# A change to a kernel

A Trainium2 kernel in raw Bass. Each change is traced through the code before it is run; then its result is given, and at the end why.

## The inputs

From the reference program:

~~~python
kernel_name = 'mk_cond_resid_d2_seqx_r2_710a6b'
~~~

The reference program's inputs, by name, type and shape:

~~~text
x: float32 [8, 512, 512]
cond_1024: float32 [8, 512]
mask_Bx1x1xS_ff0: float32 [8, 1, 1, 512]
L0_cond_c_attn_w: float32 [512, 1536]
L0_cond_c_attn_b: float32 [1536]
L0_cond_c_proj_w: float32 [512, 512]
L0_cond_c_proj_b: float32 [512]
L0_cond_uk_w: float32 [512, 512]
L0_cond_uk_b: float32 [512]
L0_cond_uv_w: float32 [512, 512]
L0_cond_uv_b: float32 [512]
L1_cond_Wx: float32 [512, 512]
L1_cond_Wh: float32 [512, 512]
L1_cond_b: float32 [512]
~~~

## The kernel

This version passes the check below. Parts that the changes do not touch are left out, as marked.

~~~python
from contextlib import ExitStack
import concourse.bass as bass
from concourse import mybir
P = 128
Q = 32
B = 8
S = 512
D = 512
H = 16
DH = D // H
C = D // P
HC = H // C
BLOCKS = S // P
PAIRS = B // 2
TRIPS = BLOCKS * PAIRS
UNITS = 2 * H
HEADS = TRIPS * UNITS
GROUPS = HEADS // HC
STEPS = S // (BLOCKS * PAIRS)
HALF = STEPS // 2
OUTS = S // HALF
SCALE = DH ** -0.5
ROOT = DH ** 0.5
BANK = 512
GROUP = 4
FIRST = (BLOCKS - 1) * P
PROBS = 4
TURNED = 6
ROOM = 2 * HC * (P + S)
VTILES = 3
TURN_LAG = 4
PV_LAG = 10
F32 = mybir.dt.float32
F32R = mybir.dt.float32r
ALU = mybir.AluOpType
ACT = mybir.ActivationFunctionType
AX = mybir.AxisListType
WEIGHT_LOADS = 16 * 2
SETUP_LOADS = 16 * 11
LAGS = {
    "DVE": {"xsplit": 0.7, "q": 0.7, "k": 0.7, "v": 0.2, "imgscore": 0.2, "score": 0.2, "turn": 0.2, "imgprob": 0.0,
            "total": 0.5, "norm": 0.2, "attnlow": 0.9, "proj": 0.2, "step": 0.1, "hist": 0.8},
    "ACT": {"xsplit": 0.0, "q": 0.2, "k": 0.2, "score": 0.8, "turn": 0.2, "imgprob": 0.2, "imgturn": 0.2,
            "rowturn": 0.2, "norm": 0.6, "step": 0.5, "out": 0.2},
    "POOL": {"mskload": 0.9, "mskscale": 1.0, "vstore": 1.0, "out": 1.0},
    "SP": {"xload": 0.8, "vimgload": 0.9, "q": 1.3, "k": 1.3, "kqload": 1.4, "vload": 0.5},
}
DENSE_KINDS = ("vfirst", "q", "k", "v", "imgscore", "imgturn", "rowturn", "proj", "out")
def block_of(g):
    return g // PAIRS
def tile_places():
    places, counts = [], [0] * (ROOM // (HC * 2 * P))
    for group in range(GROUPS):
        first = group // (8 * PAIRS) * 8 * PAIRS
        size = HC * P * (block_of(group // 8) + 2)
        n = (group - first) % (ROOM // size)
        over = [m + 1 for m, (_, _, _, at, width) in enumerate(places)
                if at < n * size + size and n * size < at + width]
        counts[n] += 1
        places.append((max(over, default=0), n, counts[n], n * size, size))
    for n in range(len(counts)):
        mine = [m for m, place in enumerate(places) if place[1] == n]
        assert all(places[b][0] > a for a, b in zip(mine, mine[1:]))
    return places
PLACES = tile_places()
def main_order():
    out, seen, loads = [], set(), [("kqload", group, 0, 0.0) for group in range(GROUPS) if not PLACES[group][0]]
    loads += [("vload", group, 0, 0.0) for group in range(VTILES)]
    def emit(events):
        for event in events:
            out.append(event)
            seen.add(event[:3])
            for load in list(loads):
                trip, k = divmod(load[1], 8)
                if (("k", trip, k % C) if load[0] == "kqload" else ("vstore", trip, k // C)) in seen:
                    out.append(load)
                    loads.remove(load)
    def chunk(g, c):
        return [("q", g, c, 1.5), ("k", g, c, 1.5), ("imgscore", g, c, 0.5)]
    def values(g, e):
        return [("vfirst", g, e, 1.45), ("v", g, e, 1.45), ("vstore", g, e, 0.0)]
    def begin(g):
        return [("xsplit", g, k, 0.0) for k in range(2)]
    def finish(g):
        return ([("proj", g, c, 1.5) for c in range(C)] + [("xload", g + 2, 0, 0.0)] * (g + 2 < TRIPS)
                + [("finished", g, 0, 0.0)])
    emit([("xload", 0, 0, 0.0), ("xload", 1, 0, 0.0), ("mskload", 0, 0, 0.0), ("mskload", 0, 1, 0.0), ("mskscale", 0, 0, 0.0), ("mskscale", 0, 1, 0.0),
          ("vimgload", 0, 0, 0.0)] + begin(0) + chunk(0, 0) + chunk(0, 1) + chunk(0, 2))
    side, until = [], 0
    for u in range(HEADS + 2 * H):
        g, h = divmod(u, UNITS)
        block, h2 = divmod(u, H)
        if h == 0 and g < TRIPS:
            side, until = values(g, 0) + chunk(g, 3) + values(g, 1), 9
        if h == 10:
            side, until = [], UNITS - 1 if g + 1 < TRIPS else H
            if 0 < g <= TRIPS:
                side += finish(g - 1)
            if g + 1 < TRIPS:
                at = max(len(side) - 1, 0)
                side[at:at] = begin(g + 1)
                side += chunk(g + 1, 0) + chunk(g + 1, 1) + chunk(g + 1, 2)
        if h2 == 8 and 0 < block <= 2 * TRIPS:
            emit([("norm", block - 1, 0, 0.9)])
            if block < 2 * TRIPS:
                emit([("vimgload", block // 2, block % 2, 0.0)])
        if h2 == 9 and 0 < block <= 2 * TRIPS:
            emit([("attnlow", block - 1, 0, 0.0)])
            if block + 1 < 2 * TRIPS:
                emit([("mskscale", (block + 1) // 2, (block + 1) % 2, 0.0)])
        if u >= PV_LAG and (u - PV_LAG) % HC == 0 and u - PV_LAG < HEADS:
            v = (u - PV_LAG) // HC
            if v + VTILES < GROUPS:
                loads.append(("vload", v + VTILES, 0, 0.0))
            emit([("pv", v, 0, 0.1 + 0.213 * (block_of(v // 8) + 1))])
        if TURN_LAG <= u < HEADS + TURN_LAG:
            v = u - TURN_LAG
            emit([("turn", v, 0, 0.05 + 0.11 * (block_of(v // UNITS) + 1))])
        if u < HEADS:
            if u % HC == HC - 1:
                loads += [("kqload", group, 0, 0.0) for group in range(GROUPS) if PLACES[group][0] == u // HC + 1]
            emit([("score", u, 0, max(0.11, 0.053 * (block_of(g) + 1)) + 0.1)])
            if h2 == 15 and block + 2 < 2 * TRIPS:
                emit([("mskload", (block + 2) // 2, block % 2, 0.0)])
        if 0 < block <= 2 * TRIPS:
            emit({1: [("imgprob", block - 1, 0, 0.0)], 2: [("total", block - 1, 0, 0.0)],
                  4: [("imgturn", block - 1, 0, 0.15)], 5: [("rowturn", block - 1, 0, 0.5)]}.get(h2, []))
        share = sum(w for *_, w in side) / max(until + 1 - h, 1)
        while side and (g >= TRIPS or h >= until or side[0][3] == 0.0 or share > side[0][3] / 2):
            share -= side[0][3]
            emit([side.pop(0)])
    return out
def order():
    main = main_order()
    begins = {g: n for n, (kind, g, i, _) in enumerate(main) if (kind, i) == ("proj", 0)}
    ends = {g: n for n, (kind, g, i, _) in enumerate(main) if kind == "finished"}
    place = {}
    for b in range(BLOCKS - 1):
        first = ends[(b + 1) * PAIRS - 1] + 1
        for n in range(PAIRS):
            last = begins[(b + 1) * PAIRS + n]
            whole = sum(w for *_, w in main[first:last])
            done, t = 0.0, 0
            for at in range(first, last):
                done += main[at][3]
                while t < STEPS and (done >= whole * (t + 0.5) / STEPS or at + 1 == last):
                    place.setdefault(at, []).append(b * P + n * STEPS + t)
                    t += 1
            first = last
    plan = {name: [] for name in ("PE", "DVE", "ACT", "POOL", "SP")}
    clock = 0.0
    def put(kind, g, i, w):
        nonlocal clock
        plan["PE"].append((len(plan["PE"]), kind, g, i))
        clock += w
        for name, lags in LAGS.items():
            if kind in lags or (name, kind, g) == ("ACT", "xsteps", 0):
                plan[name].append((clock + lags.get(kind, 0.0), kind, g, i))
    def step(t):
        if t % GROUP == 0 and t < FIRST:
            put("xsteps", t // GROUP, 0, 0.9)
        put("step", t, 0, 1.05)
        if t % GROUP == GROUP - 1:
            put("hist", t // GROUP, 0, 0.0)
        if t >= FIRST and t // GROUP + 1 < S // GROUP:
            put("xpart", t // GROUP + 1, t % GROUP, 0.2)
        if t % HALF == 2 and t > HALF:
            put("out", t // HALF - 1, 0, 0.5)
    for at, (kind, g, i, w) in enumerate(main):
        put(kind, g, i, w)
        for t in place.get(at, []):
            step(t)
    for c in range(C):
        put("xpart", FIRST // GROUP, c, 0.2)
    for t in range(FIRST, S):
        step(t)
        clock += 0.7
    put("out", OUTS - 1, 0, 0.5)
    return {name: [event[1:] for event in sorted(plan[name], key=lambda event: event[0])] for name in plan}
def attention_recurrence(nc, x, cond, mask, w_qkv, b_qk, b_v, w_proj, b_proj, uk_w, uk_b, uv_w, uv_b,
                         w_x, w_h, b_h, ident_in, causal_in, headmask_in, out):
    ORDER = order()
    JOB, DONE, uses, turn = {}, {}, [0, 0, 0], 0
    for kind, g, i in ORDER["PE"]:
        if kind in DENSE_KINDS and kind != "v":
            n = turn % (2 if ("xsteps", 0, 0) in JOB else 3)
            JOB["v" if kind == "vfirst" else kind, g, i] = n, uses[n]
            uses[n] += 1
            turn += 1
        if kind in DENSE_KINDS and kind != "vfirst":
            DONE[kind, g, i] = len(DONE) + 1
        elif (kind, g) == ("xsteps", 0):
            JOB[kind, g, i] = 2, uses[2]
    with ExitStack() as ctx:
        def sb(name, shape, dt=F32):
            return ctx.enter_context(nc.sbuf_tensor(name, shape, dt))
        def sem(name):
            return ctx.enter_context(nc.semaphore(name))
        wqkv_hi = sb("wqkv_hi", [P, C, 3 * D], F32R)
        wqkv_lo = sb("wqkv_lo", [P, C, 3 * D], F32R)
        wproj_hi = sb("wproj_hi", [P, C, D], F32R)
        wproj_lo = sb("wproj_lo", [P, C, D], F32R)
        wx = sb("wx", [P, C, D])
        wh = sb("wh", [P, C, D])
        bqk = sb("bqk", [P, 2, C])
        bv = sb("bv", [P, D])
        bproj = sb("bproj", [P, C])
        bx = sb("bx", [P, C])
        ukb = sb("ukb", [P, C])
        ident = sb("ident", [P, P])
        causal = sb("causal", [P, P])
        xin = sb("xin", [P, 2, C, 2 * P])
        xT_hi = sb("xT_hi", [P, C, 2 * P], F32R)
        xT_lo = sb("xT_lo", [P, C, 2 * P], F32R)
        qs_hi = sb("qs_hi", [P, 2, 2 * P], F32R)
        qs_lo = sb("qs_lo", [P, 2, 2 * P], F32R)
        ks_hi = sb("ks_hi", [P, 2, 2 * P], F32R)
        ks_lo = sb("ks_lo", [P, 2, 2 * P], F32R)
        kq_tiles = sb("kq", [P, ROOM], F32R)
        vbuf = sb("vbuf", [P, 2 * D + VTILES * BLOCKS * P])
        msk = sb("msk", [P, 2, S])
        kimg = sb("kimg", [P, C, B, HC])
        kimgx = sb("kimgx", [P, C, B, 2 * HC], F32R)
        vimg = sb("vimg", [H, D])
# ... lines 225 to 237 left out
        spread = sb("spread", [P, 2, D])
        x1 = sb("x1", [P, C, 2 * P * PAIRS])
        pre = sb("pre", [P, C, Q])
        states = sb("states", [P, 4 * (P + 1) + 4])
# ... lines 242 to 244 left out
        dense = [ctx.enter_context(nc.psum_tensor(f"dense{i}", [P, BANK], F32)) for i in range(2)]
        scores = [ctx.enter_context(nc.psum_tensor(f"scores{i}", [P, BANK], F32)) for i in range(2)]
        turned = [ctx.enter_context(nc.psum_tensor(f"turned{i}", [P, BANK], F32)) for i in range(2)]
        pv = ctx.enter_context(nc.psum_tensor("pv", [P, BANK], F32))
        rec = ctx.enter_context(nc.psum_tensor("rec", [P, BANK], F32))
# ... lines 250 to 266 left out
        raw_qkv = [x1_flat[:, W2 * i:W2 * (i + 1)] for i in range(5)]
        raw_qkv += [probs[:].rearrange("p a n -> p (a n)")[:, 0:W2], x1T[:].rearrange("p f t -> p (f t)")[:, 0:W2],
                    msk[:].rearrange("p e n -> p (e n)")[:, 0:W2]]
        imgTx = rbc.rearrange("p f (b h) -> p f b h", b=B)
        pre_all = pre[:].rearrange("p f q -> p (f q)")
        bxrows = kimg[:].rearrange("p c b j -> p (c b j)")
        diagonal = states[:, 1:1 + GROUP * (P + 1)].rearrange("p (s n) -> p s n", s=GROUP)[:, :, 0:P].rearrange(
            "p s (f b z) -> p f b s z", f=C, b=B)[:, :, :, :, 0]
        kq_dram = nc.dram_tensor("kq_dram", [3, PAIRS, P, C, 2, P + S], F32, kind="Internal").ap()
        v_dram = nc.dram_tensor("v_dram", [B, S, D], F32, kind="Internal").ap()
        vimg_dram = nc.dram_tensor("vimg_dram", [B, H, D], F32, kind="Internal").ap()
        weights_loaded = sem("weights_loaded")
        qkv_loaded = [sem(f"qkv_loaded{i}") for i in range(2 * C)]
        proj_loaded = sem("proj_loaded")
        bv_loaded = sem("bv_loaded")
        high_ready = sem("high_ready")
        low_ready = sem("low_ready")
        setup_loaded = sem("setup_loaded")
        setup_turned = sem("setup_turned")
        setup_copied = sem("setup_copied")
        setup_product = sem("setup_product")
        zeroed = sem("zeroed")
        image_ready = sem("image_ready")
        kimg_ready = sem("kimg_ready")
        x_loaded = [[sem(f"x_loaded{i}_{k}") for k in range(2)] for i in range(2)]
        msk_loaded = [sem(f"msk_loaded{e}") for e in range(2)]
        vimg_loaded = sem("vimg_loaded")
        vimg_stored = sem("vimg_stored")
        mask_scaled = sem("mask_scaled")
        mask_ready = sem("mask_ready")
        q_high = sem("q_high")
        k_high = sem("k_high")
        q_stored = [sem(f"q_stored{i}") for i in range(2)]
        k_stored = [sem(f"k_stored{i}") for i in range(2)]
        tile_loaded = [sem(f"tile_loaded{i}") for i in range(1 + max(place[1] for place in PLACES))]
        v_stored = [sem(f"v_stored{e}") for e in range(2)]
        v_loaded = [sem(f"v_loaded{i}") for i in range(VTILES)]
        dense_ready = sem("dense_ready")
        dense_copied = [sem(f"dense_copied{i}") for i in range(3)]
        scores_ready = sem("scores_ready")
        shifted_ready = sem("shifted_ready")
        probs_ready = sem("probs_ready")
        turned_ready = sem("turned_ready")
        turned_copied = [sem(f"turned_copied{i}") for i in range(2)]
        pv_done = sem("pv_done")
        dimg_ready = sem("dimg_ready")
        pimg_ready = sem("pimg_ready")
        total_ready = sem("total_ready")
        recip_ready = sem("recip_ready")
        rinv_ready = sem("rinv_ready")
        attn_summed = sem("attn_summed")
        attn_ready = sem("attn_ready")
        attn_high = sem("attn_high")
        attn_split = sem("attn_split")
        xT_high = sem("xT_high")
        xT_low = sem("xT_low")
        rec_ready = sem("rec_ready")
        bx_spread = sem("bx_spread")
        bx_turned = sem("bx_turned")
        bias_set = sem("bias_set")
        bank_marked = sem("bank_marked")
        hist_kept = sem("hist_kept")
        pre_ready = sem("pre_ready")
        h_ready = sem("h_ready")
        out_stored = sem("out_stored")
        def folded(ap):
            return ap.rearrange("p (j f c) -> p f j c", j=C, f=C)
        def bank(kind, g, i):
            return banks[JOB[kind, g, i][0]]
        def copied(kind, g, i):
            return dense_copied[JOB[kind, g, i][0]]
        def wait_bank(eng, kind, g, i):
            n, before = JOB[kind, g, i]
            if before:
                eng.wait_ge(dense_copied[n], before)
        def wait_dense(eng, kind, g, i):
            eng.wait_ge(dense_ready, DONE[kind, g, i])
        def wait_copied(eng, kind, g, i):
            n, before = JOB[kind, g, i]
            eng.wait_ge(dense_copied[n], before + 1)
        def heads_tile(group):
            _, _, _, at, size = PLACES[group]
            return kq_tiles[:, at:at + size].rearrange("p (j n) -> p j n", j=HC)
        def rec_bank(k):
            return scores[0] if k >= FIRST // GROUP and k % 2 == 0 else rec
        def state_tile(t):
            s = t % GROUP
            at = P * s if s < GROUP - 1 else P * s + GROUP
            return states[:, at:at + P].rearrange("p (f q) -> p f q", f=C)
        def state_cells(t):
            return state_tile(t).rearrange("p f (b z) -> p f b z", z=GROUP)[:, :, :, (t + 1) % GROUP]
        def x1_cells(g, f, e):
            p, r = divmod(g, PAIRS)
            if p % 2 == 0:
                return x1[:, f, :].rearrange("p (m b s) -> p b m s", b=B, s=GROUP)[:, 2 * r + e]
            return x1[:, f, :].rearrange("p (b s m) -> p b m s", b=B, s=GROUP)[:, 2 * r + e]
        def x1_group(k):
            b, m = divmod(k, P // GROUP)
            if b % 2 == 0:
                return x1[:, :, B * GROUP * m:B * GROUP * (m + 1)]
            return x1[:].rearrange("p f (n m) -> p f n m", m=P // GROUP)[:, :, :, m]
        def split_product(out, hi, lo, moving_hi, moving_lo, first, last):
            pe = nc.tensor
            pe.matmul(out, hi, moving_hi, start=first, stop=False)
            pe.matmul(out, hi, moving_lo, start=False, stop=False)
            return pe.matmul(out, lo, moving_hi, start=False, stop=last)
        def halves(e):
            return [(slice(None), slice(C // 2 * k, C // 2 * (k + 1)), slice(P * e, P * e + P)) for k in range(2)]
        block = ctx.enter_context(nc.Block())
        @block.sync
        def _(sp):
            for tile, a in ((ident[:], ident_in), (cond_sb, cond), (ukb[:], uk_b), (headmask, headmask_in),
                            (bv[:], uv_b.rearrange("(a n) -> a n", a=1).broadcast_to([P, D])),
                            (bqk[:], b_qk), (bproj[:], b_proj), (bx[:], b_h), (causal[:], causal_in),
                            (uk_raw, uk_w), (uv_raw, uv_w)):
                sp.dma_start(tile, a).then_inc(setup_loaded, 16)
            for i in range(2 * C):
                f, half = divmod(i, 2)
                sp.dma_start(raw_qkv[i], w_qkv[:, f, W2 * half:W2 * (half + 1)]).then_inc(qkv_loaded[i], 16)
            sp.wait_ge(setup_turned, 2 * C)
            for c in range(C):
                sp.dma_start(raw_proj[c], w_proj[:, c, :]).then_inc(proj_loaded, 16)
            for kind, g, i in ORDER["SP"]:
                p, r = divmod(g, PAIRS)
                if kind == "xload":
                    if g > 1:
                        wait_copied(sp, "proj", g - 2, C - 2)
                        wait_copied(sp, "proj", g - 2, C - 1)
                    for k in range(2):
                        sp.dma_start(xin[:, g % 2, 2 * k:2 * k + 2, :], x[g, :, 2 * k:2 * k + 2, :]
                                     ).then_inc(x_loaded[g % 2][k], 16)
                elif kind == "vimgload":
                    if (g, i) == (0, 0):
                        sp.wait_ge(vimg_stored, 16)
                    else:
                        sp.wait_ge(attn_summed, 2 * g + i)
                    sp.dma_start(vimg[:], vimg_dram[2 * r + i, :, :]).then_inc(vimg_loaded, 16)
                elif kind in ("q", "k"):
                    wait_copied(sp, kind, g, i)
                    if kind == "q":
                        parts, at, stored = (qs_hi, qs_hi, qs_lo), 0, q_stored
                    else:
                        parts, at, stored = (ks_hi, ks_lo, ks_hi), P * (p + 1), k_stored
                    for part, src in enumerate(parts):
                        sp.dma_start(kq_dram[part, r, :, i, :, at:at + P],
                                     src[:, i % 2, :].bitcast(F32).rearrange("p (e t) -> p e t", e=2)
                                     ).then_inc(stored[i % 2], 16)
                elif kind == "kqload":
                    trip, k = divmod(g, 8)
                    p, r = divmod(trip, PAIRS)
                    e, c = divmod(k, C)
                    sp.wait_ge(q_stored[c % 2], 48 * (2 * trip + c // 2 + 1))
                    sp.wait_ge(k_stored[c % 2], 48 * (2 * trip + c // 2 + 1))
                    after, n, *_ = PLACES[g]
                    if after:
                        sp.wait_ge(scores_ready, HC * after)
                    for part in range(3):
                        sp.dma_start(heads_tile(g)[Q * part:Q * part + Q].bitcast(F32),
                                     kq_dram[part, r, :, c, e, 0:P + P * (p + 1)]
                                     .rearrange("(j d) t -> d j t", d=Q)).then_inc(tile_loaded[n], 16)
                elif kind == "vload":
                    trip, k = divmod(g, 8)
                    p, r = divmod(trip, PAIRS)
                    e, c = divmod(k, C)
                    sp.wait_ge(v_stored[e], 16 * (trip + 1))
                    if g >= VTILES:
                        sp.wait_ge(pv_done, g - VTILES + 1)
                    sp.dma_start(vtile[g % VTILES][:, 0:p + 1, :],
                                 v_dram[2 * r + e, 0:P * (p + 1), P * c:P * c + P]
                                 .rearrange("(n q) d -> q n d", q=P)).then_inc(v_loaded[g % VTILES], 16)
        @block.gpsimd
        def _(pool):
            pool.wait_ge(image_ready, 2)
            pool.dma_start(vimg_dram.rearrange("b h d -> (b h) d"), vimg_heads).then_inc(vimg_stored, 16)
            pool.dma_start(bv[:], b_v.rearrange("(a n) -> a n", a=1).broadcast_to([P, D])).then_inc(bv_loaded, 16)
            for tile, w in ((wx, w_x), (wh, w_h)):
                pool.dma_start(tile[:], w).then_inc(weights_loaded, 16)
            pool.wait_ge(setup_loaded, SETUP_LOADS)
            for kind, g, i in ORDER["POOL"]:
                p, r = divmod(g, PAIRS)
                if kind == "mskload":
                    if g == 0:
                        pool.wait_ge(low_ready, 2 * C)
                    else:
                        pool.wait_ge(shifted_ready, UNITS * (g - 1) + H * (i + 1))
                    pool.dma_start(msk[:, i, 0:P * (p + 1)], mask[2 * r + i, 0, 0:1, 0:P * (p + 1)]
                                   .broadcast_to([P, P * (p + 1)])).then_inc(msk_loaded[i], 16)
                elif kind == "mskscale":
                    pool.wait_ge(msk_loaded[i], 16 * (g + 1))
                    pool.tensor_scalar(msk[:, i, 0:P * (p + 1)], msk[:, i, 0:P * (p + 1)], ROOT, None,
                                       ALU.mult).then_inc(mask_scaled, 1)
                    pool.wait_ge(mask_scaled, 2 * g + i + 1)
                    pool.tensor_tensor(msk[:, i, P * p:P * (p + 1)], msk[:, i, P * p:P * (p + 1)],
                                       causal[:], ALU.add).then_inc(mask_ready, 1)
# ... lines 461 to 467 left out
            for e in range(2):
                pool.wait_ge(v_stored[e], 16 * TRIPS)
            pool.wait_ge(vimg_stored, 16)
        @block.scalar
        def _(act):
# ... lines 473 to 480 left out
            def set_bias(k):
                if k == FIRST // GROUP:
                    act.wait_ge(shifted_ready, HEADS)
                act.copy(rec_bank(k)[:, 0:P], bxrows).then_inc(bias_set, 1)
            act.wait_ge(bx_turned, 1)
            for kind, g, i in ORDER["ACT"]:
                p, r = divmod(g, PAIRS)
                if kind == "xsplit":
                    act.wait_ge(x_loaded[g % 2][i], 16 * (g // 2 + 1))
# ... lines 490 to 492 left out
                elif kind in ("q", "k"):
                    wait_dense(act, kind, g, i)
                    n = 2 * g + i // 2
                    if kind == "q":
                        hi, t, stored, high = qs_hi, 0, q_stored, q_high
                        if g or i > 1:
                            wait_dense(act, "imgscore", *((g, i - 2) if i > 1 else (g - 1, i + 2)))
                    else:
                        hi, t, stored, high = ks_hi, 1, k_stored, k_high
                    if n:
# ... lines 503 to 505 left out
                elif kind == "score":
                    trip, u = divmod(g, UNITS)
                    n = P * (block_of(trip) + 1)
                    e, h = divmod(u, H)
                    act.wait_ge(shifted_ready, g + 1)
                    act.activation(probs[:, g % PROBS, 0:n], probs[:, g % PROBS, 0:n], ACT.Exp, scale=-1.0,
                                   bias=nmax[:, e, h:h + 1], accum_out=rowsum[:, e, h:h + 1]).then_inc(probs_ready, 1)
                elif kind == "turn" and g % 2:
                    n = P * (block_of(g // UNITS) + 1)
                    act.wait_ge(turned_ready, g + 1)
                    if g >= TURNED:
# ... lines 517 to 530 left out
                elif kind == "norm":
                    for k, mine in enumerate(halves(g % 2)):
                        act.wait_ge(attn_ready, 2 * g + k + 1)
                        act.copy(attnT_hi[mine], x1T[mine]).then_inc(attn_high, 1)
                elif kind == "xsteps":
                    act.wait_ge(bank_marked, 1)
                    set_bias(0)
# ... lines 538 to 543 left out
                elif kind == "step":
                    k, s = divmod(g, GROUP)
                    act.wait_ge(pre_ready, g + 1)
                    if s == GROUP - 1 and g < FIRST:
                        set_bias(k + 1)
                    if s == 0 and k:
                        act.wait_ge(hist_kept, k)
                    act.activation(state_cells(g), pre[:].rearrange("p f (b z) -> p f b z", z=GROUP)[:, :, :, s],
                                   ACT.Tanh).then_inc(h_ready, 1)
                    if s == GROUP - 1 and FIRST - 1 <= g < S - 1 - GROUP:
                        set_bias(k + 2)
        @block.vector
        def _(dve):
            def split_qkv(i):
                f, half = divmod(i, 2)
                part = slice(W2 * half, W2 * (half + 1))
                dve.wait_ge(high_ready, i + 1)
                dve.tensor_tensor(wqkv_lo[:, f, part], raw_qkv[i], wqkv_hi[:, f, part].bitcast(F32), ALU.subtract
                                  ).then_inc(low_ready, 1)
# ... lines 563 to 582 left out
            dve.wait_ge(kimg_ready, HC)
            dve.tensor_scalar(kimg[:], kimg[:], -SCALE, None, ALU.mult).then_inc(kimg_ready, 1)
            dve.wait_ge(kimg_ready, HC + 1)
            dve.tensor_copy(kimgx[:, :, :, 0:HC], kimg[:]).then_inc(kimg_ready, 1)
# ... lines 587 to 604 left out
            for kind, g, i in ORDER["DVE"]:
                p, r = divmod(g, PAIRS)
                if kind == "xsplit":
                    half = slice(2 * i, 2 * i + 2)
# ... lines 609 to 611 left out
                elif kind in ("q", "k"):
                    high, hi, lo, t = (q_high, qs_hi, qs_lo, 0) if kind == "q" else (k_high, ks_hi, ks_lo, 1)
                    dve.wait_ge(high, C * g + i + 1)
                    dve.scalar_tensor_tensor(out=lo[:, i % 2, :], in0=bank(kind, g, i)[:, 0:2 * P],
                                             scalar=bqk[:, t, i:i + 1], in1=hi[:, i % 2, :].bitcast(F32),
                                             op0=ALU.add, op1=ALU.subtract).then_inc(copied(kind, g, i), 1)
                elif kind == "v":
                    wait_dense(dve, kind, g, i)
                    if g == 0:
                        dve.wait_ge(bv_loaded, 16)
                    else:
                        dve.wait_ge(v_stored[i], 16 * g)
                    dve.tensor_tensor(vnew[:, i, :], bank(kind, g, i)[:, :], bv[:], ALU.add
# ... lines 625 to 630 left out
                elif kind == "score":
                    trip, u = divmod(g, UNITS)
                    n = P * (block_of(trip) + 1)
                    e, h = divmod(u, H)
                    dve.wait_ge(scores_ready, g + 1)
                    if g >= PROBS:
                        dve.wait_ge(turned_ready, g - PROBS + 1)
# ... lines 638 to 641 left out
                    dve.tensor_tensor_reduce(out=probs[:, g % PROBS, 0:n], in0=scores[g % 2][:, 0:n],
                                             in1=msk[:, e, 0:n], scale=-SCALE, scalar=nimg[:, trip % 2, e, h:h + 1],
                                             op0=ALU.add, op1=ALU.min, accum_out=nmax[:, e, h:h + 1]
                                             ).then_inc(shifted_ready, 1)
                elif kind == "turn" and g % 2 == 0:
                    n = P * (block_of(g // UNITS) + 1)
                    dve.wait_ge(turned_ready, g + 1)
                    if g >= TURNED:
# ... lines 650 to 666 left out
                elif kind == "norm":
                    dve.wait_ge(attn_summed, g + 1)
                    wait_copied(dve, "rowturn", g, 0)
                    for mine in halves(g % 2):
                        chunks = mine[1]
                        dve.tensor_tensor(x1T[mine], pv[:, :].rearrange("p (c q) -> p c q", c=C)[:, chunks, :],
                                          rbc[:, chunks, :], ALU.mult).then_inc(attn_ready, 1)
                elif kind == "attnlow":
                    for k, mine in enumerate(halves(g % 2)):
                        dve.wait_ge(attn_high, 2 * g + k + 1)
                        dve.tensor_tensor(attnT_lo[mine], x1T[mine], attnT_hi[mine].bitcast(F32),
                                          ALU.subtract).then_inc(attn_split, 1)
                elif kind == "proj":
                    wait_dense(dve, kind, g, i)
                    if i == 0 and g >= PAIRS:
                        dve.wait_ge(hist_kept, STEPS // GROUP * (g - PAIRS + 1))
                    for e in range(2):
                        mine = slice(P * e, P * e + P)
                        last = dve.scalar_tensor_tensor(
                            out=x1_cells(g, i, e), in0=bank(kind, g, i)[:, mine].rearrange("p (m s) -> p m s", s=GROUP),
                            scalar=bproj[:, i:i + 1], in1=xin[:, g % 2, i, mine].rearrange("p (m s) -> p m s", s=GROUP),
                            op0=ALU.add, op1=ALU.add)
                    last.then_inc(copied(kind, g, i), 1)
# ... lines 690 to 692 left out
                elif kind == "hist":
                    dve.wait_ge(h_ready, GROUP * (g + 1) + 1)
                    o, at = divmod(GROUP * g, HALF)
                    if at == 0 and o > 1:
                        wait_dense(dve, "out", o - 2, 0)
                    dve.tensor_tensor(hist[:, o % 2, :, :, at:at + GROUP], diagonal,
                                      x1_group(g).rearrange("p f (b s) -> p f b s", s=GROUP), ALU.add
                                      ).then_inc(hist_kept, 1)
        @block.tensor
        def _(pe):
            pe.wait_ge(setup_loaded, SETUP_LOADS)
            for e, (raw, banks) in enumerate(((uk_raw, scores + turned), (uv_raw, dense + [pv, scores[1]]))):
                for f in range(C):
                    if (e, f) == (1, C - 1):
# ... lines 707 to 729 left out
            for kind, g, i in ORDER["PE"]:
                if kind == "vfirst":
                    wait_bank(pe, "v", g, i)
                elif kind in DENSE_KINDS:
                    if kind != "v":
                        wait_bank(pe, kind, g, i)
                    d = bank(kind, g, i)
                if kind in ("q", "k"):
                    if (kind, g, i) == ("q", 0, 0):
                        pe.wait_ge(low_ready, 2 * C)
                    w0 = D * (kind == "k") + P * i
                    for f in range(C):
                        if kind == "q" and i == 0 and f % 2 == 0:
                            pe.wait_ge(xT_low, 2 * g + f // 2 + 1)
                        last = split_product(d[:, 0:2 * P], wqkv_hi[:, f, w0:w0 + P], wqkv_lo[:, f, w0:w0 + P],
                                             xT_hi[:, f, :], xT_lo[:, f, :], f == 0, f == C - 1)
                    last.then_inc(dense_ready, 1)
                elif kind in ("vfirst", "v"):
                    mine = slice(P * i, P * i + P)
                    for f in range(C // 2) if kind == "vfirst" else range(C // 2, C):
                        last = split_product(bank("v", g, i)[:, :], xT_hi[:, f, mine], xT_lo[:, f, mine],
                                             wqkv_hi[:, f, 2 * D:3 * D], wqkv_lo[:, f, 2 * D:3 * D],
                                             f == 0, f == C - 1)
                    if kind == "v":
                        last.then_inc(dense_ready, 1)
                elif kind == "imgscore":
                    wait_copied(pe, "q", g, i)
                    r = g % PAIRS
                    for e in range(2):
                        at, mine = 2 * HC * e, slice(P * e, P * e + P)
                        pe.matmul(d[:, at:at + 2 * HC], qs_hi[:, i % 2, mine], kimgx[:, i, 2 * r + e, :],
                                  start=True, stop=False)
                        last = pe.matmul(d[:, at:at + HC], qs_lo[:, i % 2, mine], kimgx[:, i, 2 * r + e, 0:HC],
                                         start=False, stop=True)
                    last.then_inc(dense_ready, 1)
                elif kind == "score":
                    trip, u = divmod(g, UNITS)
                    n = P * (block_of(trip) + 1)
                    group, j = divmod(g, HC)
                    if j == 0:
                        _, at, loads, *_ = PLACES[group]
                        pe.wait_ge(tile_loaded[at], 48 * loads)
                    if g > 1:
                        pe.wait_ge(shifted_ready, g - 1)
                    pe.matmul(scores[g % 2][:, 0:n], heads_tile(group)[0:3 * Q, j, 0:P],
                              heads_tile(group)[0:3 * Q, j, P:P + n], start=True, stop=True).then_inc(scores_ready, 1)
                elif kind == "turn":
                    p = block_of(g // UNITS)
                    pe.wait_ge(probs_ready, g + 1)
                    if g > 1:
                        pe.wait_ge(turned_copied[g % 2], g // 2)
                    for k in range(p + 1):
                        last = pe.transpose(turned[g % 2][:, P * k:P * k + P], probs[:, g % PROBS, P * k:P * k + P], ident[:])
                    last.then_inc(turned_ready, 1)
                elif kind == "pv":
                    p = block_of(g // 8)
                    c = g % C
                    for parity in range(2):
                        pe.wait_ge(turned_copied[parity], 2 * g + 2)
                    pe.wait_ge(v_loaded[g % VTILES], 16 * (g // VTILES + 1))
                    if c == 0 and g:
                        pe.wait_ge(attn_ready, 2 * (g // C))
                    for k in range(p + 1):
                        for j in range(HC):
                            last = pe.matmul(pv[Q * j:Q * j + Q, P * c:P * c + P],
                                             vtile[g % VTILES][:, k, Q * j:Q * j + Q],
                                             probsT[:, (HC * g + j) % TURNED, P * k:P * k + P],
                                             start=c == 0 and k == 0, stop=False, skip_group_check=True)
                    last.then_inc(pv_done, 1)
                elif kind == "imgturn":
                    pe.wait_ge(pimg_ready, g + 1)
                    pe.transpose(d[0:H, 0:P], pimg[:, g % 2, :], ident[:]).then_inc(dense_ready, 1)
                elif kind == "rowturn":
                    pe.wait_ge(rinv_ready, g + 1)
                    for c in range(C):
                        last = pe.transpose(d[:, P * c:P * c + P],
# ... lines 806 to 814 left out
                elif kind == "proj":
                    if g == 0 and i == 0:
                        pe.wait_ge(low_ready, 3 * C)
                    if i == 0:
# ... lines 819 to 823 left out
                    last.then_inc(dense_ready, 1)
                elif kind in ("xsteps", "xpart"):
                    if g == 0:
                        pe.wait_ge(weights_loaded, WEIGHT_LOADS)
                        wait_bank(pe, "xsteps", 0, 0)
                        pe.transpose(rec[:, 0:P], ident[:], ident[:]).then_inc(bank_marked, 1)
                    if g % (P // GROUP) == 0 and i == 0:
                        trip = g // (P // GROUP) * PAIRS + PAIRS - 1
                        for c in (C - 2, C - 1):
                            wait_copied(pe, "proj", trip, c)
                    pe.wait_ge(bias_set, g + 1)
                    for f in range(C) if kind == "xsteps" else (i,):
                        for j in range(C):
                            pe.matmul(rec_bank(g)[Q * j:Q * j + Q, 0:P], x1_group(g)[:, f],
# ... lines 838 to 853 left out
def kernel(x, cond_1024, mask_Bx1x1xS_ff0, L0_cond_c_attn_w, L0_cond_c_attn_b, L0_cond_c_proj_w,
# ... lines 855 to 866 left out
    def folded(a, axis):
        axis %= a.ndim
        cut = a.reshape(a.shape[:axis] + (C, C, Q) + a.shape[axis + 1:])
        return np.swapaxes(cut, axis, axis + 1).reshape(a.shape)
    def chunked(a):
        return np.swapaxes(a.reshape((C, P) + a.shape[1:]), 0, 1)
    inputs["x"] = (folded(x, -1).reshape(PAIRS, 2, BLOCKS, P, C, P).transpose(2, 0, 5, 4, 1, 3)
                   .reshape(BLOCKS * PAIRS, P, C, 2 * P))
    inputs["cond"] = folded(cond_1024, -1)
    for name in ("w_qkv", "w_x", "w_h", "b_proj", "b_h"):
# ... lines 877 to 885 left out
    arrays["causal_in"] = (np.triu(np.ones((P, P)), 1) * (-10000.0 * ROOT)).astype(np.float32)
    arrays["headmask_in"] = (np.arange(D)[None, :] // DH == np.arange(P)[:, None] % H).astype(np.float32)
    nc = bacc.Bacc("TRN2", target_bir_lowering=False, num_devices=1)
    aps = {name: nc.dram_tensor(name, a.shape, mybir.dt.from_np(a.dtype), kind="ExternalInput").ap()
           for name, a in arrays.items()}
    out = nc.dram_tensor("out", (B, S, D), F32, kind="ExternalOutput").ap()
# ... lines 892 to 894 left out
~~~

## The check

Each version is built for the chip and then run in the instruction-level simulator with its race detector on. The run must end, and the outputs must be finite and agree with the reference within bounds. A version can fail by a data race, a semaphore race, a deadlock, NaN or inf, wrong values, a read of memory that it has not written, or a refusal by the build. The simulator fills memory that was never written with NaN and refuses most reads of bytes that still belong to an earlier tile. The race detector takes semaphore waits and drains, with what follows from them, as order. Queue order serves between TensorE's matmuls and transposes, except in the row-tile case below; on another engine it does not order a compute instruction's write after an earlier compute instruction's read, whatever the distance. It also counts as data races, when nothing orders them, two engines on one PSUM bank and 32-partition quadrant, reads included; two matmuls from different row tiles of one tiling mode into one bank and quadrant; and two Pool instructions in which different Q7 cores both read or both write the same 16 partitions, the cores being counted from each operand's start partition. A wait on an engine's compute instruction covers its earlier compute instructions. Most reads of SBUF or PSUM bytes last written under another tensor's name are refused, padding included.

## Change 1, to the kernel above

~~~diff
--- before.py
+++ after.py
@@ -27,6 +27,8 @@
 PROBS = 4
 TURNED = 6
 ROOM = 2 * HC * (P + S)
+LOADS = 5
+FREE = (7, 5, 5, 5, 5)
 VTILES = 3
 TURN_LAG = 4
 PV_LAG = 10
@@ -49,18 +51,14 @@
 def block_of(g):
     return g // PAIRS
 def tile_places():
-    places, counts = [], [0] * (ROOM // (HC * 2 * P))
+    places, at = [], 0
     for group in range(GROUPS):
-        first = group // (8 * PAIRS) * 8 * PAIRS
         size = HC * P * (block_of(group // 8) + 2)
-        n = (group - first) % (ROOM // size)
-        over = [m + 1 for m, (_, _, _, at, width) in enumerate(places)
-                if at < n * size + size and n * size < at + width]
-        counts[n] += 1
-        places.append((max(over, default=0), n, counts[n], n * size, size))
-    for n in range(len(counts)):
-        mine = [m for m, place in enumerate(places) if place[1] == n]
-        assert all(places[b][0] > a for a, b in zip(mine, mine[1:]))
+        if at + size > ROOM:
+            at = 0
+        over = [m + 1 for m, (_, begin, width) in enumerate(places) if at < begin + width and begin < at + size]
+        places.append((max(over + [group - LOADS + 1, 0]), at, size))
+        at += size
     return places
 PLACES = tile_places()
 def main_order():
@@ -91,15 +89,12 @@
         g, h = divmod(u, UNITS)
         block, h2 = divmod(u, H)
         if h == 0 and g < TRIPS:
-            side, until = values(g, 0) + chunk(g, 3) + values(g, 1), 9
-        if h == 10:
-            side, until = [], UNITS - 1 if g + 1 < TRIPS else H
-            if 0 < g <= TRIPS:
-                side += finish(g - 1)
-            if g + 1 < TRIPS:
-                at = max(len(side) - 1, 0)
-                side[at:at] = begin(g + 1)
-                side += chunk(g + 1, 0) + chunk(g + 1, 1) + chunk(g + 1, 2)
+            side, until = (chunk(g, 3) if g == 0 else []) + values(g, 0) + values(g, 1), 9
+        if h == 10 and 0 < g <= TRIPS:
+            side, until = finish(g - 1), 13
+        if h == 10 + FREE[block_of(g)] and g + 1 < TRIPS:
+            side += begin(g + 1) + chunk(g + 1, 0) + chunk(g + 1, 1) + chunk(g + 1, 2) + chunk(g + 1, 3)
+            until = UNITS - 1
         if h2 == 8 and 0 < block <= 2 * TRIPS:
             emit([("norm", block - 1, 0, 0.9)])
             if block < 2 * TRIPS:
@@ -298,7 +293,7 @@
         k_high = sem("k_high")
         q_stored = [sem(f"q_stored{i}") for i in range(2)]
         k_stored = [sem(f"k_stored{i}") for i in range(2)]
-        tile_loaded = [sem(f"tile_loaded{i}") for i in range(1 + max(place[1] for place in PLACES))]
+        tile_loaded = [sem(f"tile_loaded{i}") for i in range(LOADS)]
         v_stored = [sem(f"v_stored{e}") for e in range(2)]
         v_loaded = [sem(f"v_loaded{i}") for i in range(VTILES)]
         dense_ready = sem("dense_ready")
@@ -345,7 +340,7 @@
             n, before = JOB[kind, g, i]
             eng.wait_ge(dense_copied[n], before + 1)
         def heads_tile(group):
-            _, _, _, at, size = PLACES[group]
+            _, at, size = PLACES[group]
             return kq_tiles[:, at:at + size].rearrange("p (j n) -> p j n", j=HC)
         def rec_bank(k):
             return scores[0] if k >= FIRST // GROUP and k % 2 == 0 else rec
@@ -417,13 +412,12 @@
                     e, c = divmod(k, C)
                     sp.wait_ge(q_stored[c % 2], 48 * (2 * trip + c // 2 + 1))
                     sp.wait_ge(k_stored[c % 2], 48 * (2 * trip + c // 2 + 1))
-                    after, n, *_ = PLACES[g]
-                    if after:
-                        sp.wait_ge(scores_ready, HC * after)
+                    if PLACES[g][0]:
+                        sp.wait_ge(scores_ready, HC * PLACES[g][0])
                     for part in range(3):
                         sp.dma_start(heads_tile(g)[Q * part:Q * part + Q].bitcast(F32),
                                      kq_dram[part, r, :, c, e, 0:P + P * (p + 1)]
-                                     .rearrange("(j d) t -> d j t", d=Q)).then_inc(tile_loaded[n], 16)
+                                     .rearrange("(j d) t -> d j t", d=Q)).then_inc(tile_loaded[g % LOADS], 16)
                 elif kind == "vload":
                     trip, k = divmod(g, 8)
                     p, r = divmod(trip, PAIRS)
@@ -767,8 +761,7 @@
                     n = P * (block_of(trip) + 1)
                     group, j = divmod(g, HC)
                     if j == 0:
-                        _, at, loads, *_ = PLACES[group]
-                        pe.wait_ge(tile_loaded[at], 48 * loads)
+                        pe.wait_ge(tile_loaded[group % LOADS], 48 * (group // LOADS + 1))
                     if g > 1:
                         pe.wait_ge(shifted_ready, g - 1)
                     pe.matmul(scores[g % 2][:, 0:n], heads_tile(group)[0:3 * Q, j, 0:P],
~~~

### Trace

**1. The diff, in order.**
- Constants: `LOADS = 5` and `FREE = (7, 5, 5, 5, 5)` are new.
- `tile_places`: a running offset through `kq_tiles` (5120 columns) replaces fixed slots. An entry is now (after, at, size).
- `main_order`: for g > 0, `chunk(g, 3)` leaves the start of trip g. All four chunks of g+1 go into `side` at h = 10+FREE. `finish` gets `until = 13`. `side` at h = 0 becomes the two `values` lists, plus chunk 3 for g = 0. The order of dense jobs on `dense_copied` changes.
- `tile_loaded`: five semaphores, indexed `group % LOADS`.
- `heads_tile`, the `kqload` wait and increment, and the `score` wait follow the new tuple.

**2. Slots of `kq_tiles`.** Sizes are 1024, 1536, 2048 and 2560 columns for blocks 0 to 3, with 32 groups each.
- Groups 0-4 sit at 0, 1024, 2048, 3072 and 4096 with after = 0. Group 5 wraps to 0 with after = 1.
- Group 31 sits at 1024. Group 32 takes 2048-3584, over groups 27 and 28, so after = 29. Group 34 takes 0-1536, over 30 and 31, so after = 32.
- Group 64 wraps to 0, over 61 and 62, so after = 63.
- Group 95 sits at 2048-4096. Group 96 takes 0-2560, over 94 and 95, so after = 96.

No tile runs past 5120, and every overlapped tile is covered by `sp.wait_ge(scores_ready, HC * PLACES[g][0])`. That closes overwriting.

**3. Does after = 96 for group 96 deadlock?** Its load is emitted just after score 383 and waits `scores_ready` 384; score 384 follows on PE. On SP the load stands at clock+1.4. An event from after score 384 could go ahead only as a `vload` (lag 0.5) within 0.9, or an `xload` or `vimgload` within 0.6. After the load come, among others, `imgscore(12, 3)` (0.5), turn 380 (0.38) and score 384 (0.312), none of which emits an SP load of those kinds, and together they carry the clock past 0.9. The load is reached, so this is a stall and no cycle.

**4. `tile_loaded[group % 5]`.** Group n's load waits for at least n-4 finished groups, so group n-5 has been scored. PE had then passed `48 * (group // LOADS + 1)` for group n-5. Two loads on one semaphore are never in flight together. The Trainium skill's DMA page asks for one semaphore per in-flight slot, and the `group - LOADS + 1` term supplies that.

**5. `FREE` index.** u ends at 543, so g ≤ 16 and `block_of(g)` ≤ 4; five entries suffice. `finish` is drained at h = 13, before h = 15 or 17. `values` is drained by h = 9, before `side` is replaced at h = 10. The indexing holds.

**6. `xT_hi` and `xT_lo`.** `begin(g + 1)` comes at h ≥ 15, after `values(g, 1)` at h ≤ 9. The last reader of trip g is still v(g,1). The wait in the `xsplit` branch is left out, but the order of last readers is unchanged.

**7. `qs`, `ks`, `nimg`.** The q and k sequence (g,0), (g,1), (g,2), (g,3), (g+1,0) is the same as before, so `DONE` of (g-1, i+2) still precedes on PE. The `imgscore` lines on DVE are left out. Chunks 0 to 2 were already computed one trip ahead.

**8. Dense banks.** `n = turn % (2 if ("xsteps", 0, 0) in JOB else 3)`. The first `xsteps` follows `finished` of trip 3, which is emitted in trip 4 at h 10-13. From trip 5's values on there are two banks. `vfirst` takes a bank that is only released by DVE's copy after `v`. Question: can two other dense jobs fall between `vfirst` and `v`?

**9. Pacing of `side` for trip 5.** Weights are 1.45, 1.45, 0, 1.45, 1.45, 0 and `until` = 9. An item is popped when share > 0.725.
- h=0: 5.8/10 = 0.58, none.
- h=1: 5.8/9 = 0.644, none.
- h=2: 5.8/8 = 0.725, a tie. Four times 1.45 comes out exactly in floating point, as the next step's units show, so `>` is false.
- h=3: 5.8/7 = 0.829, so `vfirst(5, 0)` is popped. The share turns negative and `v` stays.
- h=4: `imgturn` is emitted first, from the dictionary above the share. Then 4.35/6 = 0.725, again a tie.
- h=5: `rowturn` is emitted first. Then 4.35/5 = 0.87 pops `v`.

**10. The tie at h=4 in binary.** 1.45 is M·2^-52 with M = 0x17333333333333, so M mod 4 = 3.
- 2M is exact.
- 3M mod 4 = 1 and the spacing in [4, 8) is 4 units, so the sum rounds to 3M-1.
- Adding M gives 4M-1, which rounds to 4M. That settles h=2 as an exact tie.
- (3M-1)/6 = M/2 - 1/6 unit. The spacing in [0.5, 1) is half a unit, and M/2 is representable and nearest. The share therefore equals 1.45/2 exactly.

`share > side[0][3] / 2` is false, and `v(5, 0)` is not emitted at h=4.

**11. Banks at trip 5.** The PE order holds vfirst(5,0), imgturn(9), rowturn(9), v(5,0). With two banks: vfirst on bank a, imgturn on b, rowturn on a. An `out` between them would only bring the second use of a forward. `rowturn` runs `eng.wait_ge(dense_copied[n], before)`, where `before` counts vfirst's job. That count comes from DVE's `v` copy, which begins with `wait_dense(dve, kind, g, i)`. `dense_ready` for v is raised only under `if kind == "v"`, by matmuls after rowturn on the same PE queue. PE waits for DVE and DVE waits for PE.

**12. Contrast with the first version.** There `side` totals 9.3, so vfirst(g,0) goes at h=0 (0.93) and v at h=1 (7.85/9 = 0.87), both before imgturn. vfirst(g,1) goes at h=7 and v at h=9, past rowturn. The pair never straddled both turns. In trips 1-4 of the new version the third bank absorbs it: a, a+1, a+2, then v.

**13. Weighing.** Ring slots, load semaphores and indices close. The order vfirst, imgturn, rowturn, v on two banks is fixed when the program is built, so the cycle in trip 5 is met on every schedule. The forecast is a deadlock, at PE's wait for `rowturn` of block 9.

Verdict before the run: it deadlocks (chance of passing: 5 in 100).

### Result

The version deadlocked.

~~~text
DeadlockException: Deadlock detected!
simulate(): machine quiescent with 10 timeline(s) still parked — deadlock:
  Core 0: PE waits for ACT, ACT waits for PE.
  Core 0: PE is stuck at I-14484 (EventSemaphore, just before kernel.py:798): dense_copied1 (Sem148) is 41 and must be >= 42. ACT I-3149 (TensorCopy, kernel.py:524) would add 1, but ACT is stuck at it; 133 more instructions would add to it.
  Core 0: ACT is stuck at I-3149 (TensorCopy, kernel.py:524): dense_ready (Sem146) is 118 and must be >= 119. PE I-14488 (Matmult, kernel.py:798) would add 1, but comes 4 instructions after I-14484, where PE is stuck; 265 more instructions would add to it.
  Core 0: DVE is stuck at I-7594 (EventSemaphore, just before kernel.py:618): dense_ready (Sem146) is 118 and must be >= 120. PE I-14488 (Matmult, kernel.py:798) would add 1, but comes 4 instructions after I-14484, where PE is stuck; 265 more instructions would add to it.
  Core 0: PL is stuck at I-1955 (DMACopy, kernel.py:457): dense_copied1 (Sem148) is 41 and must be >= 42. ACT I-3149 (TensorCopy, kernel.py:524) would add 1, but ACT is stuck at it; 133 more instructions would add to it.
  Core 0: SP is stuck at I-685 (EventSemaphore, just before kernel.py:428): v_stored0 (Sem141) is 80 and must be >= 96. PL I-1955 (DMACopy, kernel.py:457) would add 16
~~~

## Trying a fix

Step 11 found it: PE's 42 on `dense_copied1` is `rowturn`'s wait for DVE's `v` copy; DVE's 120 on `dense_ready` is `v(5, 0)`, queued behind `rowturn`'s 119. The new pacing splits the pair; popping `v` directly after `vfirst` closes that gap for both halves of every trip.

~~~diff
--- before.py
+++ after.py
@@ -122,5 +122,5 @@
                   4: [("imgturn", block - 1, 0, 0.15)], 5: [("rowturn", block - 1, 0, 0.5)]}.get(h2, []))
         share = sum(w for *_, w in side) / max(until + 1 - h, 1)
-        while side and (g >= TRIPS or h >= until or side[0][3] == 0.0 or share > side[0][3] / 2):
+        while side and (g >= TRIPS or h >= until or side[0][3] == 0.0 or side[0][0] == "v" or share > side[0][3] / 2):
             share -= side[0][3]
             emit([side.pop(0)])
~~~

Once `vfirst` is popped, the same while loop pops `v`, so `imgturn` and `rowturn` cannot fall between them. Only recurrence steps can, and two `out` jobs are 16 steps apart, so at most one other bank is taken. In trip 5 the pairs go at h=3 and h=7, before `pv` at h=10. The risk is a fault in trips 5 to 15 that the deadlock hid, in left-out waits or in the SP order. A pass is likely. Chance of passing: 84 in 100.

The patched version passed the check.

The run confirms that popping `v` with `vfirst` removes the deadlock and that trips 5 to 15 hid no second fault; the patched version was not run on a chip. It cures the fault, since the PE order itself changes, and keeps the tile ring and the new chunk order. It gives up spreading `vfirst` and `v` over separate units. Another place to mend is `values`, where one entry could carry both halves.

## Why change 1 failed

A job that opens a rotating bank and closes it in a later entry tolerates fewer foreign dense jobs between the two than there are banks; the modulo in `JOB` sets that rule. Before the change the weight of `chunk(g, 3)` in `side` kept both turns out of the gap.

A chip would hang too (not run): these are the kernel's own semaphore waits, and the Trainium skill's TensorE page says matmuls start and complete in program order.

The trace in hindsight. Step 11 decided it, resting on the pacing of steps 9 and 10; the counts recompute. The message shows `rowturn` ahead of `v`, so the tie at h=4 did not emit `v`. It does not test the tie at h=2.

Step 3 is off in "an `xload` or `vimgload` within 0.6": 1.4 less the `vimgload` lag of 0.9 leaves 0.5. It is right to leave out SP's `q` and `k` (lag 1.3), since each first adds its own 1.5 to the clock. `imgscore(12, 3)`, turn 380 and score 384 cost 1.192, which carries the clock past 0.9, so its close stands.

Steps 6 and 7 lean on left-out lines. The patched version keeps the tile ring, load semaphores and chunk order and passes, which settles those doubts for the simulator.

To carry over. When a schedule change alters the pacing of work that holds a rotating bank across two queue entries, list the jobs that fall between its opening and closing entries and compare them with the number of banks in force at that point.
